# A change to a kernel

A Trainium2 kernel in raw Bass. Each change is traced through the code before it is run; then its result is given, and at the end why.

## The inputs

The reference program's inputs, by name, type and shape:

~~~text
x: float32 [2, 256, 48, 48]
L0_conv_ln_g: float32 [256]
L0_conv_ln_b: float32 [256]
L0_conv_skip_scale: float32 [1]
L0_conv_proj_W: float32 [256, 256]
L0_conv_proj_b: float32 [256]
L0_conv_in_W: float32 [64, 128]
L0_conv_conv_W: float32 [128, 1, 3, 3]
L0_conv_conv_b: float32 [128]
L0_conv_x_proj_W: float32 [4, 36, 128]
L0_conv_dt_W: float32 [4, 128, 4]
L0_conv_dt_b: float32 [4, 128]
L0_conv_A_logs: float32 [512, 16]
L0_conv_Ds: float32 [512]
L0_conv_onorm_g: float32 [128]
L0_conv_onorm_b: float32 [128]
L0_conv_out_W: float32 [128, 64]
L1_ffn_gate_w: float32 [256, 8]
L1_ffn_gate_b: float32 [8]
L1_ffn_W1: float32 [8, 256, 512]
L1_ffn_b1: float32 [8, 512]
L1_ffn_W2: float32 [8, 512, 256]
L1_ffn_b2: float32 [8, 256]
~~~

## The kernel

This version passes the check below. Parts that the changes do not touch are left out, as marked.

~~~python
import math
from contextlib import ExitStack
import concourse.bass as bass
from concourse import mybir
F32 = mybir.dt.float32
BF16 = mybir.dt.bfloat16
F32R = mybir.dt.float32r
U32 = mybir.dt.uint32
ALU = mybir.AluOpType
ACT = mybir.ActivationFunctionType
AX = mybir.AxisListType
B, C, H, W = 2, 256, 48, 48
L = H * W
NT = B * L
BR = 4
U = B * BR
DM = C // BR
D = 128
K = 4
R, N = 4, 16
WC = 768
NCH = L // WC
# ... lines 23 to 30 stand in the diff
KB = NT // 128
E, HF = 8, 512
HB = HF // 128
class Space:
    def __init__(self, nc, ctx, tag):
        self.nc, self.ctx, self.tag = nc, ctx, tag
    def sb(self, name, shape, dt=F32):
        return self.ctx.enter_context(self.nc.sbuf_tensor(f"{self.tag}_{name}", shape, dt))
    def ps(self, name, shape, dt=F32):
        return self.ctx.enter_context(self.nc.psum_tensor(f"{self.tag}_{name}", shape, dt))
    def sem(self, name):
        return self.nc.alloc_semaphore(f"{self.tag}_{name}")
def products(pe, out, highs, lows, start, stop):
    (wh, xh), (wl, xl) = highs, lows
    pe.matmul(out, wl, xh, start=start, stop=False)
    pe.matmul(out, wh, xl, start=False, stop=False)
    return pe.matmul(out, wh, xh, start=False, stop=stop)
def setup_phase(nc, P, w, keep):
    with ExitStack() as ctx:
        s = Space(nc, ctx, "setup")
        dts_rows = s.sb("dts_rows", [R, K, D])
        dtw_t = s.sb("dtw_t", [R, K, D])
        bc_rows = s.sb("bc_rows", [2 * N, K, D])
        conv_taps = s.sb("conv_taps", [128, D, 9])
        in_w2 = s.sb("in_w2", [128, D])
        ds4 = s.sb("ds4", [D, K])
        a_log = s.sb("a_log", [D, K, N])
        a_exp = s.sb("a_exp", [D, K, N])
        sel_f32 = s.sb("sel_f32", [128, N, 128])
        ps_w = s.ps("ps_w", [128, 4, 512])
        loaded, ones_set, ident_set = s.sem("loaded"), s.sem("ones_set"), s.sem("ident_set")
        weff_ps, bc_ps, exp_done, a_done = s.sem("weff_ps"), s.sem("bc_ps"), s.sem("exp_done"), s.sem("a_done")
        pool_set, dve_done = s.sem("pool_set"), s.sem("dve_done")
        loads = []
        loads.append((dts_rows[:, :, :], w["x_proj_W"][:, 0:R, :].rearrange("k c d -> c k d")))
        loads.append((dtw_t[:, :, :], w["dt_W"].rearrange("k d r -> r k d")))
        loads.append((bc_rows[:, :, :], w["x_proj_W"][:, R:, :].rearrange("k c d -> c k d")))
        for half in range(2):
            loads.append((in_w2[64 * half:64 * half + 64, :], w["in_W"]))
        loads.append((conv_taps[:, :, :], w["conv_W"].rearrange("d a y x -> (a d) (y x)").partition_broadcast(128)))
        loads.append((ds4[:, :], w["Ds"].rearrange("(k d) -> d k", k=K)))
        loads.append((keep["dt_b"][:, :], w["dt_b"].rearrange("k d -> d k")))
# ... lines 73 to 85 left out
        def _(sp):
            for dst, src in loads:
                sp.dma_start(dst, src, allow_slow_non_contiguous=True).then_inc(loaded, 16)
        @block.gpsimd
        def _(pool):
            pool.memset(keep["ident"][:, :], 0.0).then_inc(ones_set, 1)
# ... lines 92 to 99 left out
            pool.affine_select(out=keep["ident"][:, :], in_=keep["ident"][:, :], compare_op=ALU.not_equal,
# ... lines 101 to 107 left out
            pool.tensor_copy(keep["b_sel"][:, :, :], sel_f32[:, :, :])
# ... lines 109 to 112 left out
        def _(pe):
# ... lines 114 to 119 left out
            for k in range(K):
                mm = pe.transpose(ps_w[:, k, 256:256 + 2 * N], bc_rows[:, k, :], keep["ident"][0:2 * N, 0:2 * N])
# ... lines 122 to 143 left out
def norm_phase(nc, tag, src, dst, keep):
    LN = 6
    with ExitStack() as ctx:
# ... lines 147 to 157 left out
        STEP = 8
        block = ctx.enter_context(nc.Block())
        sv = src.rearrange("b (h p) (i t) -> b i p h t", h=2, t=TT)
        dv = dst.rearrange("b (h p) (i t) -> b i p h t", h=2, t=TT)
        @block.sync
        def _(sp):
            for ln in range(LN):
                sp.sem_inc(link[ln], 1)
                sp.sem_inc(gone[ln], 16)
            with sp.Fori(0, B) as b:
                with sp.Fori(0, TPI // LN) as i:
                    for ln in range(LN):
                        sp.wait_ge(link[ln], b * (STEP * TPI // LN) + i * STEP + 1)
                        sp.dma_start(x[:, ln, :, :], sv[b, i * LN + ln]).then_inc(came[ln], 16)
                    for ln in range(LN):
                        sp.wait_ge(link[ln], b * (STEP * TPI // LN) + i * STEP + STEP + 1)
# ... lines 174 to 177 left out
        def _(pe):
            with pe.Fori(0, NTT // LN) as i:
# ... lines 180 to 184 left out
                for ln in range(LN):
                    pe.wait_ge(link[ln], i * STEP + 4)
# ... lines 187 to 190 left out
        def _(dve):
            with dve.Fori(0, NTT // LN) as i:
                for ln in range(LN):
                    dve.wait_ge(link[ln], i * STEP + 2)
                    mean = ps_m[:, ln, 0:TT].unsqueeze(1).to_broadcast([128, 2, TT])
                    dve.tensor_tensor(xc[:, ln, :, :], x[:, ln, :, :], mean, ALU.subtract).then_inc(link[ln], 1)
                for ln in range(LN):
                    dve.wait_ge(link[ln], i * STEP + 7)
# ... lines 199 to 201 left out
        def _(act):
            with act.Fori(0, NTT // LN) as i:
                for ln in range(LN):
                    act.wait_ge(link[ln], i * STEP + 3)
                    act.wait_ge(gone[ln], i * 16 + 16)
                    act.activation(sq[:, ln, :, :], xc[:, ln, :, :], ACT.Square).then_inc(link[ln], 1)
                for ln in range(LN):
                    act.wait_ge(link[ln], i * STEP + 5)
                    act.activation(sd[:, ln, :], ps_v[:, ln, 0:TT], ACT.Ln, bias=keep["eps"][:, 0:1]).then_inc(link[ln], 1)
                for ln in range(LN):
                    act.wait_ge(link[ln], i * STEP + 6)
                    act.activation(rs[:, ln, :], sd[:, ln, :], ACT.Exp, scale=-0.5).then_inc(link[ln], 1)
                for ln in range(LN):
                    act.wait_ge(link[ln], i * STEP + 8)
                    for h in range(2):
                        last = act.activation(sq[:, ln, h, :], xc[:, ln, h, :], ACT.Identity,
                                              scale=keep["ln_g"][:, h:h + 1], bias=keep["ln_b"][:, h:h + 1])
                    last.then_inc(link[ln], 1)
def turned(x, at, size):
    return x.rearrange("p (w h) -> p h w", h=H)[:, at // W:(at + size) // W, :]
def like(x, view):
    return x if len(view.shape) == 2 else x.rearrange("p (a b) -> p a b", b=W)
def delta_phase(nc, P, keep):
    with ExitStack() as ctx:
# ... lines 226 to 229 left out
        ring = lambda name: [s.sb(f"{name}{i}", [128, WC]) for i in range(3)]
        mag, pos, lg, dm = ring("mag"), ring("pos"), ring("lg"), ring("dm")
        dd = [s.sb(f"dd{i}", [128, 2, WC]) for i in range(3)]
        bc = [s.sb(f"bc{i}", [4 * N, L]) for i in range(2)]
# ... lines 234 to 248 left out
        UP = U // 2
# ... lines 250 to 253 left out
        bcd = P["bc"].rearrange("u (r p) b n l -> u p b r n l", p=PAIRS)
        cutd = P["cut"].rearrange("u (r p) a n l -> u p a r n l", p=PAIRS)
        @block.sync
        def _(sp):
# ... lines 258 to 261 left out
            def keep_bc(u, unit, p):
                sp.wait_ge(b_taken, unit * Q + 6 * p + 6 + 1)
                for b in range(2):
                    sp.dma_start(bcd[u, p, b], bc[p][32 * b:32 * b + 32, :]).then_inc(bc_out[p], 16)
                sp.wait_ge(lo_done, unit * PAIRS + p + 1)
                for a, cut in enumerate((b_hi, b_lo)):
                    sp.dma_start(cutd[u, p, a], cut[p][:, :].bitcast(F32)).then_inc(bc_out[p], 16)
            def pair(i, last):
                for k in range(2):
# ... lines 271 to 273 left out
                    if not last:
                        load_image(i * 2 + (k + 2), k)
                    for q, (d, c) in enumerate(order):
                        t = k * Q + q
                        sp.wait_ge(du_done, unit * Q + q + 2)
                        sp.dma_start(P["dd"][i * 2 + k, d, c], dd[t % 3][:, :, :]).then_inc(dd_out[t % 3], 16)
# ... lines 280 to 285 left out
            with sp.Fori(0, UP - 1) as i:
                pair(i, False)
            pair(UP - 1, True)
            for k in range(3):
                sp.wait_ge(dd_out[k], 16 * (U * Q // 3) + 16)
            for k in range(2):
                sp.wait_ge(bc_out[k], 64 * U + 64)
                sp.wait_ge(xs_out[k], 16 * UP + 16)
        @block.tensor
        def _(pe):
            def convolve(unit, k, t):
# ... lines 297 to 299 left out
                for dy in range(3):
                    rows = slice(r0 + dy, r0 + dy + TT // W)
                    pe.matmul(o, keep["w_pair"][:, dy, :], pad[:, k, rows, 0:W], start=dy == 0, stop=False)
                    mm = pe.matmul(o, keep["w_one"][:, dy, :], pad[0:64, k, rows, 2:W + 2], start=False, stop=dy == 2)
                mm.then_inc(c_full, 1)
            def pair(i, last):
                for k in range(2):
                    unit = i * 2 + k
                    pe.wait_ge(x_done, unit + 1)
                    for q, (d, c) in enumerate(order):
# ... lines 310 to 313 left out
                        for h in range(2):
                            at = c * WC + h * HW_
                            mm = pe.matmul(ps_a[(k * Q + q) % 3][:, h, 0:HW_], keep["w_eff"][:, d, :], x[:, at:at + HW_], start=True, stop=True)
                        mm.then_inc(a_full, 1)
                        pe.wait_ge(b_taken, unit * Q + q + 1)
                        at = (q % 6) * HW_
                        pe.matmul(ps_b[:, 0:HW_], keep["w_bc"][:, q // 6, :], x[:, at:at + HW_], start=True, stop=True).then_inc(b_full, 1)
                        if q % 2 == 1 and not (last and k):
# ... lines 322 to 327 left out
            with pe.Fori(0, UP - 1) as i:
# ... lines 329 to 331 left out
        def _(act):
# ... lines 333 to 339 left out
            def cut(unit, p):
                act.wait_ge(b_taken, unit * Q + 6 * p + 6 + 1)
                act.wait_ge(bc_out[p], unit * 64 + 64)
                act.activation(b_hi[p][:, :], bc[p][0:2 * N, :], ACT.Copy).then_inc(hi_done, 1)
            def pair(i, last):
                for k in range(2):
                    unit = i * 2 + k
                    for q, (d, c) in enumerate(order):
# ... lines 348 to 352 left out
                        act.activation(ps_a[j][:, :, 0:HW_], halves(mag[j]), ACT.Exp, scale=-1.0).then_inc(ex_done, 1)
# ... lines 354 to 356 left out
                        if q == 8:
                            cut(unit, 0)
                    cut(unit, 1)
                    if not (last and k):
                        silu(unit + 1, (k + 1) % 2)
            for k in range(2):
                act.sem_inc(xs_out[k], 16)
                act.sem_inc(bc_out[k], 64)
            for k in range(3):
                act.sem_inc(dd_out[k], 16)
            silu(0, 0)
            with act.Fori(0, UP - 1) as i:
# ... lines 369 to 371 left out
        def _(dve):
# ... lines 373 to 386 left out
            def end(i, unit, k, q):
# ... lines 388 to 390 left out
                dve.tensor_tensor(halves(dd[j][:, 0, :]), ps_a[j][:, :, 0:HW_], halves(pos[j]), ALU.add).then_inc(delta_done, 1)
            def pair(i, last):
                for k in range(2):
                    unit = i * 2 + k
                    def take_bc(q):
                        p, at = q // 6, (q % 6) * HW_
# ... lines 397 to 399 left out
                        dve.tensor_copy(bc[p][:, at:at + HW_], ps_b[:, 0:HW_]).then_inc(b_taken, 1)
                    for q in range(Q):
# ... lines 402 to 405 left out
                        if q % 2 == 1 and not (last and k):
                            if q == 1:
                                n = (k + 1) % 2
                                dve.wait_ge(xs_out[n], i * 16 + 16 * k + 16)
                                dve.wait_ge(du_done, unit * Q + 1)
                            take_conv(unit + 1, (k + 1) % 2, q // 2)
                        correct(unit, k, q)
                        if q % 3 == 2:
                            for r in range(q - 2, q + 1):
                                add_log(unit, k, r)
                                if r > q - 2:
                                    end(i, unit, k, r - 1)
                            end(i, unit, k, q)
            dve.memset(pad[:, :, :, :], 0.0).then_inc(cleared, 1)
            dve.sem_inc(delta_done, 3)
            dve.sem_inc(du_done, 1)
            dve.sem_inc(b_taken, 1)
            dve.sem_inc(c_taken, 1)
            for t in range(TPI):
                take_conv(0, 0, t)
            with dve.Fori(0, UP - 1) as i:
                pair(i, False)
            pair(UP - 1, True)
        @block.gpsimd
        def _(pool):
            def lower(unit, p):
                pool.wait_ge(hi_done, unit * PAIRS + p + 1)
                pool.tensor_tensor(b_lo[p][:, :], bc[p][0:2 * N, :], b_hi[p][:, :].bitcast(F32), ALU.subtract).then_inc(lo_done, 1)
            with pool.Fori(0, UP) as i:
                for k in range(2):
                    unit = i * 2 + k
                    pool.wait_ge(x_done, unit + 1)
                    for q, (d, c) in enumerate(order):
                        t = k * Q + q
                        x = xs[k] if q < 6 else xt[k]
                        pool.wait_ge(delta_done, unit * Q + q + 1 + 3)
                        pool.tensor_tensor(dd[t % 3][:, 1, :], dd[t % 3][:, 0, :], x[:, c * WC:c * WC + WC], ALU.mult).then_inc(du_done, 1)
                        if q == 0:
                            pool.tensor_copy(xt[k][:, :].rearrange("p (w h) -> p w h", h=H),
                                             xs[k][:, :].rearrange("p (h w) -> p w h", h=H)).then_inc(xt_done, 1)
                        if q == 8:
                            lower(unit, 0)
                    lower(unit, 1)
def scan_phase(nc, P, keep):
# ... lines 450 to 460 stand in the diff
        dd_here = [s.sem(f"dd_here{i}") for i in range(2)]
        c_here = [s.sem(f"c_here{i}") for i in range(CR)]
        b_here = [s.sem(f"b_here{i}") for i in range(SR)]
# ... lines 464 to 475 stand in the diff
        @block.sync
        def _(sp):
            def load_step(u, st, tile0):
                k, cn, _, _ = steps[st]
                sp.wait_ge(scan_done, tile0 + 3)
# ... lines 481 to 486 stand in the diff
            def load_b(u, t, first):
                st, n = divmod(t, N)
                k, cn, _, _ = steps[st]
                f = soft_at(t)
                if not (first and f < SR):
                    sp.wait_ge(bu_done, u * NS + f - SR + 1)
                sp.dma_start(b_rep[f % SR][:, :], P["bc"][u, k, 0, n, cn * WC:cn * WC + WC].partition_broadcast(128)).then_inc(b_here[f % SR], 16)
            def unit(u, first, last):
                for t in range(TILES):
                    st, n = divmod(t, N)
                    k, cn, _, _ = steps[st]
                    at = u * TILES + t
                    if first and st == 0 and n == 0:
                        for q in range(2):
# ... lines 501 to 506 stand in the diff
                            load_step(u, nxt, u * TILES + nxt * N - N)
                        elif not last:
                            load_step(u + 1, 0, u * TILES + nxt * N - N)
                    if n == 6 and (st or not first):
                        sp.wait_ge(y_taken, u * STEP + st + 1)
                        if st:
                            store(u, st - 1)
                        else:
                            store(u - 1, STEP - 1)
                    if first and t == 0:
                        for a in range(EARLY):
                            if a % N in SOFT:
                                load_b(u, a, True)
                    ahead = t + EARLY
                    if ahead % N in SOFT:
                        if ahead < TILES:
                            load_b(u, ahead, first)
                        elif not last:
                            load_b(u + 1, ahead - TILES, False)
                    if not (first and t < CR):
                        sp.wait_ge(hc_done, at - CR + 1)
                    sp.dma_start(c_rep[t % CR][:, :], P["bc"][u, k, 1, n, cn * WC:cn * WC + WC].partition_broadcast(128)).then_inc(c_here[t % CR], 16)
            for q in range(2):
                sp.sem_inc(y_out[q], 16)
            sp.wait_ge(cut_clear, 2)
            unit(0, True, False)
            with sp.Fori(1, U - 1) as u:
                unit(u, False, False)
            unit(U - 1, False, True)
            sp.wait_ge(y_taken, U * STEP + 1)
            store(U - 1, STEP - 1)
            for q in range(2):
# ... lines 539 to 552 stand in the diff
                    pe.wait_ge(y_taken, u * STEP + st + 1)
                pe.wait_ge(hc_done, u * TILES + t + 1)
# ... lines 555 to 572 stand in the diff
        def _(act):
            def take_y(u, st):
# ... lines 575 to 614 stand in the diff
                _, _, fresh, back = steps[st]
# ... lines 616 to 625 stand in the diff
                view = (lambda a: a[:, WC - 1::-1] if a.shape[1] == WC else a[:, 0:WC][:, WC - 1::-1]) if back else (lambda a: a[:, 0:WC])
                at = 0 if back else WC - 1
                start = 0.0 if fresh else h[n][:, at:at + 1]
                dve.tensor_tensor_scan(view(h[n]), view(x), view(y), start, ALU.mult, ALU.add).then_inc(scan_done, 1)
            def unit(u, first):
                for t in range(TILES):
                    if t % N in HARD:
                        multiply(u, t)
                    if t:
                        scan(u, t - 1, first)
                    elif not first:
                        scan(u - 1, TILES - 1, False)
            for q in range(2):
                dve.memset(cut[q][:, :].bitcast(F32), 0.0).then_inc(cut_clear, 1)
            dve.sem_inc(scan_done, 3)
            unit(0, True)
            with dve.Fori(1, U) as u:
                unit(u, False)
            scan(U - 1, TILES - 1, False)
        @block.gpsimd
        def _(pool):
# ... lines 647 to 653 stand in the diff
                    pool.wait_ge(scan_done, u * TILES + tile + 1 + 3)
                pool.tensor_tensor(bu[f % SR][:, :], dd[st % 2][:, 1, :], b_rep[f % SR][:, :], ALU.mult).then_inc(bu_done, 1)
            def weigh(u, t):
                pool.wait_ge(scan_done, u * TILES + t + 1 + 3)
                pool.wait_ge(c_here[t % CR], u * (16 * TILES // CR) + 16 * (t // CR) + 16)
                pool.wait_ge(sum_done, u * TILES + t + 1)
                pool.tensor_tensor(hc[t % HR][:, :], h[t % N][:, :], c_rep[t % CR][:, :], ALU.mult).then_inc(hc_done, 1)
            def unit(u, first, last):
                for t in range(TILES):
                    if first and t == 0:
                        for a in range(AHEAD):
                            if a % N in SOFT:
                                drive(u, a, True)
                    ahead = t + AHEAD
                    if ahead % N in SOFT:
                        if ahead < TILES:
                            drive(u, ahead, first)
                        elif not last:
                            drive(u + 1, ahead - TILES, False)
                    weigh(u, t)
            pool.sem_inc(sum_done, HR)
            unit(0, True, False)
            with pool.Fori(1, U - 1) as u:
                unit(u, False, False)
            unit(U - 1, False, True)
def merge_phase(nc, P, keep):
    LN = 6
    LAST = 13
    with ExitStack() as ctx:
        s = Space(nc, ctx, "merge")
        y4 = s.sb("y4", [128, 2, K, L])
        xn = s.sb("xn", [DM, 2, L])
        xs = s.sb("xs", [128, 2, L])
        lane = lambda name, p=128: [s.sb(f"{name}{i}", [p, TT]) for i in range(LN)]
        a, b, yy, yc, sq, sd = (lane(n) for n in ("a", "b", "yy", "yc", "sq", "sd"))
        rs, ya, z = sd, sq, yc
        ps_s = [s.ps(f"ps_s{i}", [128, 512]) for i in range(LN)]
        ps_z = ps_s
        came = [s.sem(f"came{i}") for i in range(2)]
        link = [s.sem(f"link{i}") for i in range(LN)]
        gone = [s.sem(f"gone{i}") for i in range(LN)]
        b_done = s.sem("b_done")
# ... lines 696 to 702 left out
        def _(sp):
            for ln in range(LN):
                sp.sem_inc(link[ln], PU + 1)
                sp.sem_inc(gone[ln], 16)
            with sp.Fori(0, U // 2) as i:
# ... lines 708 to 715 left out
        def _(pool):
            with pool.Fori(0, U // 2) as i:
# ... lines 718 to 725 left out
        def _(dve):
            with dve.Fori(0, U // 2) as i:
                for k in range(2):
                    dve.wait_ge(came[k], i * (16 * (K + 2)) + 16 * (K + 2))
                    for g in range(TL):
                        base = i * (2 * PU) + (k * PU + g * LAST + PU + 1)
                        for ln in range(LN):
                            at = (g * LN + ln) * TT
                            dve.wait_ge(link[ln], base)
                            dve.tensor_tensor(a[ln][:, :], y4[:, k, 0, at:at + TT], y4[:, k, 2, at:at + TT], ALU.add).then_inc(link[ln], 1)
                        for ln in range(LN):
                            at = (g * LN + ln) * TT
                            dve.wait_ge(link[ln], base + 1)
                            dve.scalar_tensor_tensor(yy[ln][:, :], xs[:, k, at:at + TT], keep["d_sum"][:, 0:1],
# ... lines 740 to 751 left out
                        for ln in range(LN):
                            at = (g * LN + ln) * TT
                            dve.wait_ge(link[ln], base + 12)
                            dve.scalar_tensor_tensor(z[ln][0:DM, :], xn[:, k, at:at + TT], keep["skip"][:, 0:1], ps_z[ln][0:DM, 0:TT],
                                                     ALU.mult, ALU.add).then_inc(link[ln], 1)
        @block.tensor
        def _(pe):
            with pe.Fori(0, U // 2) as i:
# ... lines 760 to 772 left out
        def _(act):
            with act.Fori(0, U // 2) as i:
                for k in range(2):
                    for g in range(TL):
# ... lines 777 to 783 left out
                        for ln in range(LN):
                            act.wait_ge(link[ln], base + 8)
                            act.activation(rs[ln][:, :], sd[ln][:, :], ACT.Exp, scale=-0.5).then_inc(link[ln], 1)
                        for ln in range(LN):
                            act.wait_ge(link[ln], base + 10)
                            act.activation(ya[ln][:, :], yy[ln][:, :], ACT.Identity, scale=keep["onorm_g"][:, 0:1],
# ... lines 790 to 793 left out
            for ln in range(LN):
                act.wait_ge(gone[ln], 16 * U * TL + 16)
def project_phase(nc, P, keep, f_hi, f_lo):
    LN = 3
    LAST = 17
    with ExitStack() as ctx:
# ... lines 800 to 810 left out
        at = lambda x, i, ln: x[:, :, bass.ds(i * (LN * TT) + ln * TT, TT)]
        both = lambda x: x.unsqueeze(1).to_broadcast([128, 2, TT])
        @block.sync
        def _(sp):
            for ln in range(LN):
                sp.sem_inc(link[ln], 1)
                sp.sem_inc(gone[ln], 16)
            with sp.Fori(0, B) as b:
                with sp.Fori(0, TPI // LN) as i:
# ... lines 820 to 828 left out
        def _(pe):
            with pe.Fori(0, NTT // LN) as i:
# ... lines 831 to 853 left out
        def _(act):
            with act.Fori(0, NTT // LN) as i:
                for ln in range(LN):
                    act.wait_ge(link[ln], i * LAST + 2)
                    act.wait_ge(gone[ln], i * 16 + 16)
                    for h in range(2):
                        last = act.activation(x1[:, ln, h, :], ps_x[:, ln, h, 0:TT], ACT.Identity, bias=keep["proj_b"][:, h:h + 1])
                    last.then_inc(link[ln], 1)
# ... lines 862 to 867 left out
                for ln in range(LN):
                    act.wait_ge(link[ln], i * LAST + 8)
                    act.activation(rs[:, ln, :], sd[:, ln, :], ACT.Exp, scale=-0.5).then_inc(link[ln], 1)
# ... lines 871 to 873 left out
                for ln in range(LN):
                    act.wait_ge(link[ln], i * LAST + 13)
                    act.activation(ln2[:, ln, :], lm[:, ln, :], ACT.Ln, scale=2.0 ** 40).then_inc(link[ln], 1)
                for ln in range(LN):
                    act.wait_ge(link[ln], i * LAST + 14)
                    act.activation(inv[:, ln, :], ln2[:, ln, :], ACT.Exp, scale=-0.5, bias=keep["ln_2_20"][:, 0:1]).then_inc(link[ln], 1)
                for ln in range(LN):
                    act.wait_ge(link[ln], i * LAST + 16)
                    act.activation(at(f_hi, i, ln), xc[:, ln, :, :], ACT.Copy).then_inc(link[ln], 1)
        @block.vector
        def _(dve):
            with dve.Fori(0, NTT // LN) as i:
# ... lines 886 to 897 left out
                for ln in range(LN):
                    dve.wait_ge(link[ln], i * LAST + 17)
                    dve.tensor_tensor(at(f_lo, i, ln), xc[:, ln, :, :], at(f_hi, i, ln).bitcast(F32), ALU.subtract).then_inc(link[ln], 1)
def attention_phase(nc, keep, f_hi, f_lo, o_t, den):
    with ExitStack() as ctx:
# ... lines 903 to 915 left out
        def _(pe):
            for n in range(KB):
# ... lines 918 to 920 left out
                for q in range(4):
                    j, h = 2 * (n % (KB // 2)) + q // 2, q % 2
                    mm = pe.transpose(ps_s[n % 4][:, q * 128:q * 128 + 128], f[:, h, j * 128:j * 128 + 128].bitcast(F32), keep["ident"][:, :])
# ... lines 924 to 931 left out
            pe.sem_inc(o_read, 1)
            with pe.Fori(0, NTT) as q:
# ... lines 934 to 947 left out
        def _(act):
            with act.Fori(0, NTT) as q:
# ... lines 950 to 954 left out
        def _(dve):
# ... lines 956 to 959 left out
            with dve.Fori(0, NTT) as q:
# ... lines 961 to 966 left out
        def _(pool):
            with pool.Fori(0, NTT) as q:
# ... lines 969 to 971 left out
def blend_phase(nc, P, keep, f_hi, f_lo, o_t, den):
    LN = 3
    LAST = 19
    with ExitStack() as ctx:
# ... lines 976 to 988 left out
        at = lambda x, i, ln: x[:, :, bass.ds(i * (LN * TT) + ln * TT, TT)]
# ... lines 990 to 992 left out
        def _(sp):
            for ln in range(LN):
                sp.sem_inc(gone[ln], 16)
            with sp.Fori(0, NTT // LN) as i:
# ... lines 997 to 1005 left out
        def _(dve):
# ... lines 1007 to 1012 left out
            for ln in range(LN):
                dve.sem_inc(link[ln], 1)
            with dve.Fori(0, NTT // LN) as i:
                for ln in range(LN):
                    dve.wait_ge(link[ln], i * LAST + 1)
                    w = den_w[:, bass.ds(i * (LN * BL) + ln * BL, BL)].unsqueeze(2).to_broadcast([128, BL, 128])
                    eye = keep["ident"][:, :].unsqueeze(1).to_broadcast([128, BL, 128])
                    dve.tensor_tensor(dg[:, ln, :, :], eye, w, ALU.mult).then_inc(link[ln], 1)
                for ln in range(LN):
                    dve.wait_ge(link[ln], i * LAST + 3)
                    dve.tensor_tensor(aa[:, ln, :, :], at(o_t, i, ln), both(ps_b[:, ln, 0:TT]), ALU.mult).then_inc(link[ln], 1)
                for ln in range(LN):
                    dve.wait_ge(link[ln], i * LAST + 4)
                    dve.scalar_tensor_tensor(mm_[:, ln, :, :], at(f_lo, i, ln).bitcast(F32), 0.8, aa[:, ln, :, :], ALU.mult, ALU.add).then_inc(link[ln], 1)
                for ln in range(LN):
                    dve.wait_ge(link[ln], i * LAST + 5)
                    dve.scalar_tensor_tensor(mm_[:, ln, :, :], at(f_hi, i, ln).bitcast(F32), 0.8, mm_[:, ln, :, :], ALU.mult, ALU.add).then_inc(link[ln], 1)
# ... lines 1030 to 1042 left out
                for ln in range(LN):
                    dve.wait_ge(link[ln], i * LAST + 19)
                    dve.tensor_tensor(at(o_t, i, ln), xc[:, ln, :, :], both(rs[:, ln, :]), ALU.mult).then_inc(link[ln], 1)
        @block.tensor
        def _(pe):
            with pe.Fori(0, NTT // LN) as i:
# ... lines 1049 to 1068 left out
        def _(act):
            with act.Fori(0, NTT // LN) as i:
# ... lines 1071 to 1073 left out
                for ln in range(LN):
                    act.wait_ge(link[ln], i * LAST + 9)
                    act.activation(ln2[:, ln, :], lm[:, ln, :], ACT.Ln, scale=2.0 ** 40).then_inc(link[ln], 1)
                for ln in range(LN):
                    act.wait_ge(link[ln], i * LAST + 10)
                    act.activation(inv[:, ln, :], ln2[:, ln, :], ACT.Exp, scale=-0.5, bias=keep["ln_2_20"][:, 0:1]).then_inc(link[ln], 1)
# ... lines 1080 to 1085 left out
                for ln in range(LN):
                    act.wait_ge(link[ln], i * LAST + 18)
                    act.activation(rs[:, ln, :], sd[:, ln, :], ACT.Exp, scale=-0.5).then_inc(link[ln], 1)
def gate_phase(nc, P, w, keep, xl, we):
    with ExitStack() as ctx:
# ... lines 1091 to 1131 left out
        def _(pool):
            for n in range(E):
                last = pool.memset(iota[:, n:n + 1], float(n))
            last.then_inc(iota_done, 1)
            for n, (_, parts, hi, lo) in enumerate(srcs):
                pool.wait_ge(hi_cut, n + 1)
                v = raw[n % 3][:, :].rearrange("p (h n) -> p h n", h=parts)
                pool.tensor_tensor(lo, v, hi.bitcast(F32), ALU.subtract).then_inc(lo_cut, 1)
        @block.tensor
        def _(pe):
# ... lines 1142 to 1147 left out
            for n in range(KB // 4):
                if n >= 2:
                    pe.wait_ge(moved, n - 1)
                for q in range(4):
                    j = 4 * n + q
                    mm = pe.transpose(ps_t[n % 2][0:E, q * 128:q * 128 + 128], cw[:, j, :], keep["ident"][:, :])
                mm.then_inc(turned, 1)
        @block.scalar
        def _(act):
            for n, (_, parts, hi, _) in enumerate(srcs):
# ... lines 1158 to 1162 left out
                act.activation(hi, raw[n % 3][:, :].rearrange("p (h n) -> p h n", h=parts), ACT.Copy).then_inc(hi_cut, 1)
        @block.vector
        def _(dve):
# ... lines 1166 to 1169 left out
            for j in range(KB):
                last = dve.max(top[:, j, :], lg[:, j, :])
            last.then_inc(step_done, 1)
# ... lines 1173 to 1175 left out
            for j in range(KB):
                last = dve.max_index(idx[:, j, :], top[:, j, :], lg[:, j, :])
            last.then_inc(step_done, 1)
# ... lines 1179 to 1201 left out
def expert_phase(nc, P, keep, xl, we, out):
    with ExitStack() as ctx:
# ... lines 1204 to 1208 left out
        ring = lambda name, dt=F32: [s.sb(f"{name}{i}", [128, TT], dt) for i in range(4)]
        hg, h_hi, h_lo = ring("hg"), ring("h_hi", F32R), ring("h_lo", F32R)
# ... lines 1211 to 1221 left out
        def _(sp):
# ... lines 1223 to 1226 left out
            def image(b, last):
                for n in range(TPI):
                    if not last or n + 1 < TPI:
# ... lines 1230 to 1232 left out
            sp.sem_inc(o_read, 2)
            for k in range(2):
                sp.sem_inc(gone[k], 16)
            load(0, 0)
            with sp.Fori(0, B - 1) as b:
# ... lines 1238 to 1242 left out
        def _(pe):
            def up(k, m):
                e, hb = divmod(m, HB)
# ... lines 1246 to 1256 left out
            def pair(i, last):
                for k in range(2):
# ... lines 1259 to 1262 left out
                    for m in range(M):
                        e, hb = divmod(m, HB)
                        if m + 2 < M:
                            up(k, m + 2)
                        elif m == M - 1 and not (last and k):
# ... lines 1268 to 1275 left out
            with pe.Fori(0, NTT // 2 - 1) as i:
# ... lines 1277 to 1279 left out
        def _(act):
            def cut(t):
                act.activation(x_hi[:, :, :], xl[:, :, bass.ds(t * TT, TT)], ACT.Copy).then_inc(x_cut, 1)
            def high(t, m):
                act.wait_ge(hw_done, t * M + m + 1)
                act.activation(h_hi[m % 4][:, :], hg[m % 4][:, :], ACT.Copy).then_inc(hi_done, 1)
            def tile(t, last):
                for m in range(M):
                    e, hb = divmod(m, HB)
                    act.wait_ge(h_full, t * M + m + 1)
                    act.activation(hg[m % 4][:, :], ps_h[m % 4][:, 0:TT], ACT.Gelu, bias=we["b1"][:, e, hb:hb + 1]).then_inc(g_done, 1)
                    if m == M - 1 and not last:
                        cut(t + 1)
# ... lines 1293 to 1295 left out
            cut(0)
            with act.Fori(0, NTT - 1) as t:
# ... lines 1298 to 1300 left out
        def _(pool):
            pool.sem_inc(hi_done, 1)
            with pool.Fori(0, NTT) as i:
# ... lines 1304 to 1307 left out
        def _(dve):
            def cut(t):
                dve.wait_ge(x_cut, t * 2 + 1)
                dve.tensor_tensor(x_lo[:, :, :], xl[:, :, bass.ds(t * TT, TT)], x_hi[:, :, :].bitcast(F32), ALU.subtract).then_inc(x_cut, 1)
            def pair(i, last):
                for k in range(2):
                    for m in range(M):
                        e, hb = divmod(m, HB)
# ... lines 1316 to 1319 left out
                    if not (last and k):
                        cut(i * 2 + (k + 1))
# ... lines 1322 to 1324 left out
            cut(0)
            with dve.Fori(0, NTT // 2 - 1) as i:
                pair(i, False)
            pair(NTT // 2 - 1, True)
def conv_attn_hybrid_kernel(nc, x, w0, w1, out):
    dram = lambda name, shape, dt=F32: nc.dram_tensor(name, shape, dt).ap()
    P = {
        "xn": dram("xn_dram", (B, C, L)),
        "xs": dram("xs_dram", (U, 128, L)),
        "dd": dram("dd_dram", (U, K, NCH, 128, 2, WC)),
        "bc": dram("bc_dram", (U, K, 2, N, L)),
        "cut": dram("cut_dram", (U, K, 2, N, L)),
        "y": dram("y_dram", (U, K, NCH, 128, WC)),
# ... lines 1338 to 1343 left out
    with ExitStack() as ctx:
        s = Space(nc, ctx, "keep")
        shapes = {
            "ident": [128, 128], "ones_c": [128, 128], "ones": [128, 128], "eps": [128, 1], "ln_2_20": [128, 1],
# ... lines 1348 to 1355 left out
        keep = {name: s.sb(name, shape) for name, shape in shapes.items()}
        with nc.cleanup_on_exit(), ExitStack() as mamba:
            m = Space(nc, mamba, "layer0")
            keep |= {name: m.sb(name, shape) for name, shape in scan_shapes.items()}
            keep["b_sel"] = m.sb("b_sel", [128, N, 128], F32R)
# ... lines 1361 to 1395 left out
~~~

## The check

Each version is built for the chip and then run in the instruction-level simulator with its race detector on. The run must end, and the outputs must be finite and agree with the reference within bounds. A version can fail by a data race, a semaphore race, a deadlock, NaN or inf, wrong values, a read of memory that it has not written, or a refusal by the build. The simulator fills memory that was never written with NaN and refuses most reads of bytes that still belong to an earlier tile.

## Change 1, to the kernel above

~~~diff
--- before.py
+++ after.py
@@ -23,8 +23,11 @@
 HW_ = WC // 2
 STEPS = K * NCH
 PAIRS = 2
-SOFT = (2, 5, 8, 11, 14)
-HARD = tuple(n for n in range(N) if n not in SOFT)
+SOFT = (4, 12)
+WARM = (1, 3, 6, 8, 10, 13, 15)
+HARD = tuple(n for n in range(N) if n not in SOFT + WARM)
+NB = WC // 128
+FLIP, HEAT = 10, 2
 TT = 384
 NTT = NT // TT
 TPI = L // TT
@@ -450,11 +453,14 @@
     with ExitStack() as ctx:
         s = Space(nc, ctx, "scan")
         ring = lambda name, n, shape=(128, WC), dt=F32: [s.sb(f"{name}{i}", list(shape), dt) for i in range(n)]
-        CR, SR, PR, HR = 6, 3, 3, 6
+        CR, SR, PR, HR, DR, WR = 6, 2, 3, 6, 4, 2
         dd = ring("dd", 2, (128, 2, WC))
         cut = ring("cut", 2, dt=F32R)
         c_rep, b_rep = ring("c_rep", CR), ring("b_rep", SR)
-        da, bu = ring("da", SR), ring("bu", SR)
+        da, bu = ring("da", DR), ring("bu", SR)
+        rows = ring("rows", 2, (N, WC))
+        du_t = ring("du_t", 2, (128, WC + NB * N))
+        warm = ring("warm", WR, (128, NB, 128))
         h, hc, y = ring("h", N), ring("hc", HR), ring("y", 2)
         ps_p = [s.ps(f"ps_p{i}", [128, 1024]) for i in range(PR)]
         ps_y = s.ps("ps_y", [128, 1024])
@@ -464,12 +470,19 @@
         y_out = [s.sem(f"y_out{i}") for i in range(2)]
         cut_clear, spread_done, ex_done, mult_done, bu_done, scan_done, hc_done, sum_done, y_taken = (
             s.sem(x) for x in ("cut_clear", "spread_done", "ex_done", "mult_done", "bu_done", "scan_done", "hc_done", "sum_done", "y_taken"))
+        flip_full, flip_read, warm_done, turned_done = (s.sem(x) for x in ("flip_full", "flip_read", "warm_done", "turned_done"))
         STEP = STEPS
         TILES = STEP * N
-        NH, NS = STEP * len(HARD), STEP * len(SOFT)
+        NH, NS, NW = STEP * len(HARD), STEP * len(SOFT), STEP * len(WARM)
         steps = [(p + 2 * r, (NCH - 1 - c if r else c), c == 0, r) for p in range(PAIRS) for r in range(2) for c in range(NCH)]
         hard_at = lambda t: (t // N) * len(HARD) + sum(n in HARD for n in range(t % N))
         soft_at = lambda t: (t // N) * len(SOFT) + sum(n in SOFT for n in range(t % N))
+        warm_at = lambda t: (t // N) * len(WARM) + sum(n in WARM for n in range(t % N))
+        cool_at = lambda t: t - soft_at(t)
+        place = lambda t: (t // N) * (N + 1) + t % N + (t % N >= FLIP)
+        flip_place = lambda st: st * (N + 1) + FLIP
+        tile_at = {place(t): t for t in range(-N, STEP * N)}
+        cool = {cool_at(t): t for t in range(-N, STEP * N) if t % N not in SOFT}
         pieces = [(0, 512), (512, WC)]
         AHEAD, BEHIND, EARLY = 3, 8, 5
         block = ctx.enter_context(nc.Block())
@@ -481,6 +494,7 @@
                 sp.wait_ge(hc_done, tile0)
                 sp.dma_start(dd[st % 2][:, :, :], P["dd"][u, k, cn]).then_inc(dd_here[st % 2], 16)
                 sp.dma_start(cut[st % 2][0:2 * N, :].bitcast(F32), P["cut"][u, k, :, :, cn * WC:cn * WC + WC].rearrange("a n l -> (a n) l")).then_inc(dd_here[st % 2], 16)
+                sp.dma_start(rows[st % 2][:, :], P["bc"][u, k, 0, :, cn * WC:cn * WC + WC]).then_inc(dd_here[st % 2], 16)
             def store(u, st):
                 k, cn, _, _ = steps[st]
                 sp.dma_start(P["y"][u, k, cn], y[st % 2][:, :]).then_inc(y_out[st % 2], 16)
@@ -501,6 +515,7 @@
                             kk, cc, _, _ = steps[q]
                             sp.dma_start(dd[q][:, :, :], P["dd"][u, kk, cc]).then_inc(dd_here[q], 16)
                             sp.dma_start(cut[q][0:2 * N, :].bitcast(F32), P["cut"][u, kk, :, :, cc * WC:cc * WC + WC].rearrange("a n l -> (a n) l")).then_inc(dd_here[q], 16)
+                            sp.dma_start(rows[q][:, :], P["bc"][u, kk, 0, :, cc * WC:cc * WC + WC]).then_inc(dd_here[q], 16)
                     if n == 8 and not (first and st == 0):
                         nxt = st + 1
                         if nxt < STEP:
@@ -539,14 +554,38 @@
                 sp.wait_ge(y_out[q], 16 * (U * STEP // 2) + 16)
         @block.tensor
         def _(pe):
-            def spread(u, t):
+            def slot_free(u, at, first, last):
+                before = at - PR
+                if last and before == flip_place(STEP - 1):
+                    before -= PR
+                if before % (N + 1) == FLIP:
+                    pe.wait_ge(flip_read, u * STEP + before // (N + 1) + 3)
+                elif not first or before >= 0:
+                    pe.wait_ge(scan_done, u * TILES + tile_at[before] + 1 + 3)
+            def flip(u, st, at, first, last):
+                pe.wait_ge(dd_here[st % 2], u * (48 * STEP // 2) + 48 * (st // 2) + 48)
+                slot_free(u, at, first, last)
+                o = ps_p[at % PR]
+                for b in range(NB):
+                    pe.transpose(o[:, b * 128:b * 128 + 128], dd[st % 2][:, 1, b * 128:b * 128 + 128], keep["ident"][:, :])
+                for b in range(NB):
+                    mm = pe.transpose(o[:, WC + b * N:WC + b * N + N], rows[st % 2][:, b * 128:b * 128 + 128], keep["ident"][0:N, 0:N])
+                mm.then_inc(flip_full, 1)
+            def spread(u, t, first, last):
                 st, n = divmod(t, N)
                 if n == 0:
-                    pe.wait_ge(dd_here[st % 2], u * (32 * STEP // 2) + 32 * (st // 2) + 32)
-                pe.wait_ge(scan_done, u * TILES + t + 1)
+                    pe.wait_ge(dd_here[st % 2], u * (48 * STEP // 2) + 48 * (st // 2) + 48)
+                slot_free(u, place(t), first, last)
                 for lo, hi in pieces:
-                    mm = pe.matmul(ps_p[t % PR][:, lo:hi], keep["b_sel"][:, n, :], cut[st % 2][:, lo:hi], start=True, stop=True)
+                    mm = pe.matmul(ps_p[place(t) % PR][:, lo:hi], keep["b_sel"][:, n, :], cut[st % 2][:, lo:hi], start=True, stop=True)
                 mm.then_inc(spread_done, 1)
+            def turn(u, t, first, last):
+                slot_free(u, place(t), first, last)
+                w = warm_at(t)
+                pe.wait_ge(warm_done, u * NW + w + 1)
+                for b in range(NB):
+                    mm = pe.transpose(ps_p[place(t) % PR][:, b * 128:b * 128 + 128], warm[w % WR][:, b, :], keep["ident"][:, :])
+                mm.then_inc(turned_done, 1)
             def sum_up(u, t):
                 st, n = divmod(t, N)
                 if n == 0:
@@ -555,18 +594,29 @@
                 for lo, hi in pieces:
                     mm = pe.matmul(ps_y[:, lo:hi], keep["ident"][:, :], hc[t % HR][:, lo:hi], start=n == 0, stop=n == N - 1)
                 mm.then_inc(sum_done, 1)
-            def unit(u, first):
+            def unit(u, first, last):
                 for t in range(TILES):
+                    if t % N == FLIP:
+                        st = t // N + 1
+                        if st < STEP:
+                            flip(u, st, flip_place(st - 1), first, last)
+                        elif not last:
+                            flip(u + 1, 0, flip_place(STEP - 1) - STEP * (N + 1), False, False)
                     if t % N in HARD:
-                        spread(u, t)
+                        spread(u, t, first, last)
+                    elif t % N in WARM:
+                        turn(u, t, first, last)
                     if t >= BEHIND:
                         sum_up(u, t - BEHIND)
                     elif not first:
                         sum_up(u - 1, TILES + t - BEHIND)
             pe.wait_ge(cut_clear, 2)
-            unit(0, True)
-            with pe.Fori(1, U) as u:
-                unit(u, False)
+            flip(0, 0, -N - 1 + FLIP, True, False)
+            pe.wait_ge(flip_read, 2)
+            unit(0, True, False)
+            with pe.Fori(1, U - 1) as u:
+                unit(u, False, False)
+            unit(U - 1, False, True)
             for t in range(TILES - BEHIND, TILES):
                 sum_up(U - 1, t)
         @block.scalar
@@ -575,40 +625,78 @@
                 act.wait_ge(sum_done, u * TILES + st * N + N + HR)
                 act.wait_ge(y_out[st % 2], u * (16 * STEP // 2) + 16 * (st // 2) + 16)
                 act.activation(y[st % 2][:, :], ps_y[:, 0:WC], ACT.Copy).then_inc(y_taken, 1)
-            def unit(u, first):
+            def read_flip(u, st, first):
+                act.wait_ge(flip_full, u * STEP + st + 1)
+                if not first or st > 1:
+                    act.wait_ge(warm_done, u * NW + (st - 1) * len(WARM))
+                place = flip_place(st - 1) if st else flip_place(STEP - 1) - STEP * (N + 1)
+                act.activation(du_t[st % 2][:, :], ps_p[place % PR][:, 0:WC + NB * N], ACT.Copy).then_inc(flip_read, 1)
+            def heat(u, t, first):
+                st, n = divmod(t, N)
+                w = warm_at(t)
+                act.wait_ge(flip_read, u * STEP + st + 2)
+                if not (first and w < WR):
+                    act.wait_ge(turned_done, u * NW + w - WR + 1)
+                for b in range(NB):
+                    at = WC + b * N + n
+                    last = act.activation(warm[w % WR][:, b, :], du_t[st % 2][:, b * 128:b * 128 + 128], ACT.Identity,
+                                          scale=du_t[st % 2][:, at:at + 1])
+                last.then_inc(warm_done, 1)
+            def unit(u, first, last):
                 for t in range(TILES):
                     st, n = divmod(t, N)
                     k, _, _, _ = steps[st]
                     if n == 0:
-                        act.wait_ge(dd_here[st % 2], u * (32 * STEP // 2) + 32 * (st // 2) + 32)
+                        act.wait_ge(dd_here[st % 2], u * (48 * STEP // 2) + 48 * (st // 2) + 48)
                     if n == 5:
                         if st:
                             take_y(u, st - 1)
                         elif not first:
                             take_y(u - 1, STEP - 1)
-                    if n in HARD:
-                        dst = da[hard_at(t) % SR][:, :]
-                        if not (first and hard_at(t) < SR):
-                            before = hard_at(t) - SR
-                            tile = next(x for x in range(-TILES, TILES) if x % N in HARD and hard_at(x) == before)
-                            act.wait_ge(scan_done, u * TILES + tile + 1 + 3)
+                    if n == FLIP + 1:
+                        if st + 1 < STEP:
+                            read_flip(u, st + 1, first)
+                        elif not last:
+                            read_flip(u + 1, 0, False)
+                    ahead = t + HEAT
+                    if ahead % N in WARM:
+                        if ahead < TILES:
+                            heat(u, ahead, first)
+                        elif not last:
+                            heat(u + 1, ahead - TILES, False)
+                    if n in SOFT:
+                        dst = ps_p[place(t) % PR][:, 0:WC]
+                        before = place(t) - PR
+                        if last and before == flip_place(STEP - 1):
+                            before -= PR
+                        if before % (N + 1) == FLIP:
+                            act.wait_ge(flip_read, u * STEP + before // (N + 1) + 3)
+                        else:
+                            act.wait_ge(scan_done, u * TILES + tile_at[before] + 1 + 3)
                     else:
-                        dst = ps_p[t % PR][:, 0:WC]
-                        act.wait_ge(scan_done, u * TILES + t + 1)
+                        dst = da[cool_at(t) % DR][:, :]
+                        if not (first and cool_at(t) < DR):
+                            act.wait_ge(scan_done, u * TILES + cool[cool_at(t) - DR] + 1 + 3)
                     act.activation(dst, dd[st % 2][:, 0, :], ACT.Exp, scale=keep["a_neg"][:, k, n:n + 1]).then_inc(ex_done, 1)
             act.sem_inc(y_taken, 1)
-            unit(0, True)
-            with act.Fori(1, U) as u:
-                unit(u, False)
+            act.sem_inc(flip_read, 1)
+            read_flip(0, 0, True)
+            for t in range(HEAT):
+                if t in WARM:
+                    heat(0, t, True)
+            unit(0, True, False)
+            with act.Fori(1, U - 1) as u:
+                unit(u, False, False)
+            unit(U - 1, False, True)
             take_y(U - 1, STEP - 1)
         @block.vector
         def _(dve):
             def multiply(u, t):
                 st = t // N
                 if t % N == 0:
-                    dve.wait_ge(dd_here[st % 2], u * (32 * STEP // 2) + 32 * (st // 2) + 32)
+                    dve.wait_ge(dd_here[st % 2], u * (48 * STEP // 2) + 48 * (st // 2) + 48)
                 dve.wait_ge(spread_done, u * NH + hard_at(t) + 1)
-                x = ps_p[t % PR][:, 0:WC]
+                x = ps_p[place(t) % PR][:, 0:WC]
                 dve.tensor_tensor(x, x, dd[st % 2][:, 1, :], ALU.mult).then_inc(mult_done, 1)
             def scan(u, t, first):
                 st, n = divmod(t, N)
@@ -616,10 +704,13 @@
                 dve.wait_ge(ex_done, u * TILES + t + 1)
                 if n in HARD:
                     dve.wait_ge(mult_done, u * NH + hard_at(t) + 1)
-                    x, y = da[hard_at(t) % SR], ps_p[t % PR]
+                    x, y = da[cool_at(t) % DR], ps_p[place(t) % PR]
+                elif n in WARM:
+                    dve.wait_ge(turned_done, u * NW + warm_at(t) + 1)
+                    x, y = da[cool_at(t) % DR], ps_p[place(t) % PR]
                 else:
                     dve.wait_ge(bu_done, u * NS + soft_at(t) + 1)
-                    x, y = ps_p[t % PR], bu[soft_at(t) % SR]
+                    x, y = ps_p[place(t) % PR], bu[soft_at(t) % SR]
                 if not first or t >= N:
                     dve.wait_ge(hc_done, u * TILES + t - N + 1)
                     dve.wait_ge(scan_done, u * TILES + t - N + 1 + 3)
@@ -647,7 +738,7 @@
             def drive(u, t, first):
                 st, n = divmod(t, N)
                 f = soft_at(t)
-                pool.wait_ge(dd_here[st % 2], u * (32 * STEP // 2) + 32 * (st // 2) + 32)
+                pool.wait_ge(dd_here[st % 2], u * (48 * STEP // 2) + 48 * (st // 2) + 48)
                 pool.wait_ge(b_here[f % SR], u * (16 * NS // SR) + 16 * (f // SR) + 16)
                 if not (first and f < SR):
                     tile = next(x for x in range(-TILES, TILES) if x % N in SOFT and soft_at(x) == f - SR)
~~~

### Trace

1. Hunks in order.
- Constants: `SOFT` (4, 12), `WARM` of 7, `HARD` becomes 0, 2, 5, 7, 9, 11, 14; `NB`=6, `FLIP`=10, `HEAT`=2.
- Rings: `SR` 2, `da` on `DR`=4; new `rows`, `du_t`, `warm`.
- New semaphores `flip_full`, `flip_read`, `warm_done`, `turned_done`, and index maps.
- Sync: a third DMA per step, into `rows`.
- PE: `flip`, `turn`, `slot_free`, last unit peeled.
- ACT: `read_flip`, `heat`, exp destination swapped to SOFT→`ps_p`.
- DVE and Pool: 48 for 32; `place(t)` indexing; WARM scan.

2. Ring arithmetic. STEP=12, TILES=192. There are 17 places per step, so 204 per unit, and 204/3=68 keeps `ps_p` slots aligned across units. Cool tiles: 14·12=168, /4=42. Warm: 84, /2. Soft: 24, /2. Every ring closes at the unit boundary. PSUM stays at 3·2 banks plus two for `ps_y`, which is 8. The flip uses columns 0–863 of 1024; its 128-wide blocks and its 16-wide blocks from 768 cross no bank.

3. SBUF growth: one tile net lost among `da`/`bu`/`b_rep` (−3072), `rows` +6144, `du_t` +6912, `warm` +6144: 16128 bytes. The scan rings total 154368 bytes per partition; usable space is about 212992. The shapes in `keep` are partly left out, so the total cannot be formed, but about 58 KB remain for them.

4. Do the 48 counts match? `load_step` and the first-unit preload each issue three DMAs with 16 on `dd_here[st % 2]`. Six steps per parity give 288 = `48 * STEP // 2`. Could a later load fill an earlier wait? `load_step` for st+1 waits `scan_done` and `hc_done` through step st−1, the former user of that parity. Those scans depend on that step's spreads, drives, exps and turns, hence on its flip and every wait on that count. The same chain protects `rows` and `dd` from being overwritten under the flip's reads.

5. `flip_read` values. ACT adds 1, then `read_flip(0,0)` makes 2; the read of step s in unit u makes 12u+s+2. The flip at place 17·st+10 carries step st+1, giving 12u+st+3, which is the `before // (N + 1) + 3` wait. At the unit end, place 197 carries (u+1, 0): 12u+14 against 12(u+1)+2, equal. `heat` waits `st + 2`, its own step.

6. Slot ownership, first trips. The initial flip is at −7, slot 2; `before`=−10 is skipped in the first unit. PE then stops at `pe.wait_ge(flip_read, 2)`, so places 0 to 2 may start unguarded. Tile 3: place 3, `before` 0, waits scan 0. Tile 4 is SOFT, so ACT waits scan 1. Flip place 10 waits scan 7. Tile 10 at place 11 waits scan 8; tile 11 at place 12 waits scan 9; tile 12 (SOFT) at place 13 has `before` 10 and waits `flip_read`. Every non-flip tile's scan reads `ps_p`, so `scan_done` is the true release, and it keeps two engines off one bank.

7. Unit boundary and last unit. The flip for (u+1, 0) is given at −7; −7 mod 3 = 2 = 197 mod 3. `before` −10 maps to tile −9 (n=7), and the wait is (u+1)·192−9+4. In the last unit no flip occupies 197; tile 188 (n=12) at place 200 is the only one behind it, and `before -= PR` gives 194, n=7, a scanned tile of the same slot. `tile_at` covers t from −16, enough for −3 to −1.

8. Does the WARM path hold the right data? `dd[:,1]` blocks transpose to `[l, d]`; `rows` blocks give B at column `WC + b*N + n` on partition l. `heat` scales row l by that B, and `turn` restores `[d, l]`. That is du·B in unreversed order, as HARD gives; `view` reverses later. Operands: fp32 transposes into PSUM, `ident[0:16,0:16]` for 16 partitions, a `[128,1]` scale. All are legal by the forms used elsewhere. No accumulation is open in these banks, so the zero-region clears that the Trainium skill describes for PSUM harm nothing.

9. Reuse of `warm` and `du_t`. `heat` waits `turned_done` for w−2 before overwriting; `turn` waits `warm_done`; in ACT's strict FIFO the six activations finish with the last one's increment. `read_flip(st)` waits `warm_done` at (st−1)·7, all heats through st−2, the previous holder of that buffer. `heat` for tile 1 of unit 0 is issued before the loop; later units receive theirs from `ahead - TILES`.

10. Does `take_y` deadlock? ACT at n=5 waits for the sum of the previous tile 15, which PE does at its n=7. PE needs turn 6, whose heat ran at ACT t=4, and spread 7, which needs scan 4. Scan 4 needs exp 4 (already issued) and drive 4, which Pool runs at t=1. DVE's multiply 5 needs only scan 2. So PE reaches n=7.

11. Does the flip deadlock? ACT at n=11 waits `flip_full`; by then exps through 10 and heats through tile 10 (tile 12 is not WARM) are issued. PE's flip before t=10 needs scan 7 and the load SP issues at n=8. SP needs `y_taken` from ACT n=5 and older scans. PE's n=8 `sum_up` needs `y_taken`, also past. Flip proceeds.

12. Remaining heats: heat 13 at ACT t=11 needs turn 8; heat 15 at t=13 needs turn 10 (scan 8); next heat 1 at t=15 needs turn 13 (scan 10); heat 3 at t=1 needs turn 15 (scan 12). Each points to an earlier tile than the exp then issued. The `da` wait reaches four cool tiles back, and DVE's multiply-before-scan needs only scan of place−3. No cycle.

13. Pool and `b_rep`: `load_b` waits `bu_done` f−1; the drive waits scan of f−2; `EARLY`=5 loads tile 4, and `AHEAD`=3 drives it at t=1. With f=0 the search finds x=−12, skipped when first. `read_flip` assigns a local `place` that `flip_place` does not use, so no name breaks.

14. Weighing: no fault was found. The riskiest access is the flip's use of a `ps_p` slot across the unit boundary and its absence in the last unit, closed by `if last and before == flip_place(STEP - 1): before -= PR`. Left over are the unseen space in `keep` and the total count of semaphores. The forecast is a pass.

Verdict before the run: it passes the check (chance of passing: 87 in 100).

### Result

The version passed the check.

## Why change 1 passed

A near version deadlocked:

~~~text
DeadlockException: Deadlock detected!
simulate(): machine quiescent with 6 timeline(s) still parked — deadlock:
  The program has branches, so an instruction said to be still to come may never run.
  Core 0: ACT is stuck at I-15500 (Activation, kernel.py:676): scan_flip_read (Sem176) is 97 and must be >= 98. Everything found on this core that adds to it has run; ACT I-15396 (Activation, kernel.py:631) is the last in program order.
[cut]
~~~

From that version to this one (the hunks that bear on the fault; 4 others are left out):

~~~diff
--- before.py
+++ after.py
@@ -666,4 +668,6 @@
                         dst = ps_p[place(t) % PR][:, 0:WC]
                         before = place(t) - PR
+                        if last and before == flip_place(STEP - 1):
+                            before -= PR
                         if before % (N + 1) == FLIP:
                             act.wait_ge(flip_read, u * STEP + before // (N + 1) + 3)
~~~

The weakest place was the reuse of slot 2 of `ps_p` at the end of the last unit. In every earlier unit place 197 holds the flip for the next unit's step 0, so tile 188 (n = 12, SOFT) at place 200 waits on `flip_read`, not on a scan. The last unit skips that flip and its read: `elif not last: read_flip(u + 1, 0, False)`.

`flip_read` ends at 1 + 8·12 = 97. Place 200 in unit 7 would ask for 7·12 + 197 // 17 + 3 = 98. The near version's message gives that pair: ACT stuck, 97 against 98, nothing left to add.

The passing version differs on ACT by `if last and before == flip_place(STEP - 1):` and `before -= PR`. `before` becomes 194, tile 183 (n = 7), the last real user of slot 2 before place 200. ACT then waits for `scan_done` of tile 183, whose scan reads that slot, so the write of tile 188's exp follows that read.

The rule comes from the code and the message: a wait may only ask for increments the program issues. Elsewhere the slot order rests on every non-flip tile's scan reading `ps_p`, and on `flip_read` for flip places. A run on the chip: not run.

The trace in hindsight. The forecast was right. Step 7 decided it: it names tile 188 at place 200 as the one tile behind the missing flip, and place 194 as its replacement; the counts in the near version's message and the printed repair bear this out. Step 1 is wrong to say that the exp destination was swapped: SOFT tiles wrote `ps_p` before as well, only the test is turned round, and what is new is that WARM tiles write `da`. Recounted and holding: 16128 and 154368 bytes, 288 per parity, `flip_read` 12u+14 at the boundary, tile −9 for `before` −10, and the turns and scans behind the heats in step 12. Step 3 rested on left-out lines for `keep`, and step 8 called operands legal "by the forms used elsewhere", a precedent rather than a rule. The pass settles for the checker the doubts about space, semaphore count and operand legality; on the chip they stay not run.

To carry over. When a peeled last iteration drops a producer from a shared slot ring, compute the largest value each wait asks for there against the increments really issued, and check that the redirected wait names the slot's last actual reader.
